# A change to a kernel

A Trainium2 kernel in raw Bass. Each change is traced through the code before it is run; then its result is given, and at the end why.

## The inputs

The reference program's inputs, by name, type and shape:

~~~text
L0_attn_x: float32 [8, 512, 256]
L0_attn_log_A_real: float32 [256, 64]
L0_attn_A_imag: float32 [256, 64]
L0_attn_C_re: float32 [256, 64]
L0_attn_C_im: float32 [256, 64]
L0_attn_log_dt: float32 [256]
L0_attn_D: float32 [256]
L0_attn_ln_w: float32 [256]
L0_attn_ln_b: float32 [256]
L0_ffn_ln_g: float32 [256]
L0_ffn_ln_b: float32 [256]
L0_ffn_rW: float32 [256, 8]
L0_ffn_rb: float32 [8]
L0_ffn_W1: float32 [8, 256, 512]
L0_ffn_b1: float32 [8, 512]
L0_ffn_W2: float32 [8, 512, 256]
L0_ffn_b2: float32 [8, 256]
~~~

## The kernel

This version passes the check below. Parts that the changes do not touch are left out, as marked.

~~~python
import concourse.bass as bass
from concourse import mybir
from concourse.alu_op_type import AluOpType as ALU
F32 = mybir.dt.float32
F32R = mybir.dt.float32r
BF16 = mybir.dt.bfloat16
I32 = mybir.dt.int32
U32 = mybir.dt.uint32
ACT = mybir.ActivationFunctionType
AX = mybir.AxisListType
P = 128
B, T, H, N = 8, 512, 256, 64
E, F = 8, 512
EPS = 1e-5
KT = T // P
QN, PN = 32, 16
SLOTS = QN + 2 * PN
REGION = B * T + P
LAG = 3
# ... lines 20 to 26 left out
KB = 1024
# ... lines 28 to 30 left out
        self.eng, self.sem, self.n = eng, sem, 0
# ... lines 32 to 37 left out
def program(nc, x, fwd_tab, inv_tab, lag_tab, slot_scale, slot_off, ident_in, upper_in, tile_tab, lar, aim, cre, cim,
            ldt, d_skip, ln_w, ln_b, ffn_g, ffn_b, r_w, r_b, w1, b1, w2, b2, out, dbg=None):
    sems = {}
    def sem(name):
        if name not in sems:
            sems[name] = nc.alloc_semaphore(name)
        return sems[name]
# ... lines 45 to 52 stand in the diff
    zn += [at(f"zn{i}", [P, 4, W], F32, o0 + 4 * (i - 2) * 4 * W) for i in (2, 3)]
    xn = at("xn", [P, 4, H], F32, o0)
    pm = [at(f"pm{i}", [P, 2, 2, H], F32, o0 + (4 + 4 * i) * KB) for i in range(2)]
# ... lines 56 to 62 stand in the diff
    o = at("o", [P, 4, H], F32, o0 + 58 * KB)
    dl = at("dl", [P, 4, H], F32, o0 + 62 * KB)
    zt = at("zt", [P, 2, T], F32, o0 + 66 * KB)
    lwb = at("lwb", [P, 2, H], F32, o0 + 70 * KB)
    k_sb = at("k_sb", [P, 64 * QN], F32, o0 + 44 * KB)
    kh = at("kh", [P, 2, T], F32, o0 + 54 * KB)
# ... lines 69 to 76 stand in the diff
    ident = at("ident", [P, P], F32, c0)
    upper = at("upper", [P, 2, P], BF16, c0 + 512)
    upper_f = at("upper_f", [P, 2, P], F32, o0 + 58 * KB)
    sc = at("sc", [P, SLOTS], F32, c0 + 1024)
    so = at("so", [P, SLOTS], F32, c0 + 1280)
    dtv = at("dtv", [P, 2, 2], F32, c0 + 1536)
    st = at("st", [P, 4, 4, 6], F32, c0 + 5568)
    mv = [at(f"mv{i}", [P, 4, 2], F32, c0 + 1664 + 32 * i) for i in range(4)]
    sd = at("sd", [P, 4, 4], F32, c0 + 1792)
    eps = at("eps", [P, 2], F32, c0 + 1856)
    rs = at("rs", [P, 4, 8], F32, c0 + 1920)
# ... lines 88 to 108 left out
    d_rep = at("d_rep", [P, H], F32, o0 + 72 * KB)
# ... lines 110 to 116 left out
    b2r = at("b2r", [P, E, H], F32, o0 + 16 * KB)
    z_in = [at(f"z_in{i}", [P, W], F32, o0 + 24 * KB + 1056 * i) for i in range(2)]
    z_f = at("z_f", [P, 2, P], F32, o0 + 27 * KB)
    b1r = at("b1r", [P, E, F], F32, o0 + 28 * KB)
    y_sb = [at(f"y_sb{i}", [P, H], F32, o0 + (44 + i) * KB) for i in range(2)]
    hb = at("hb", [P, F], F32, o0 + 46 * KB)
    z_hl = [at(f"z_hl{i}", [P, 2, 2, P], F32R, o0 + (53 + 2 * i) * KB) for i in range(2)]
    hg = [at(f"hg{i}", [P, F], F32, o0 + (57 + 2 * i) * KB) for i in range(2)]
    h_hl = [at(f"h_hl{i}", [P, 2, 4, P], F32R, o0 + (61 + 4 * i) * KB) for i in range(2)]
    m0 = o0 + 48 * KB
# ... lines 127 to 136 left out
    cmp_t = at("cmp_t", [P, TILES + 1, E], F32, o0 + 57 * KB)
    cmp_n = at("cmp_n", [P, TILES + 1, E], F32, o0 + 60 * KB)
    tf = at("tf", [P, 3, TILES + 1], F32, o0 + 63 * KB)
    iot = at("iot", [P, 2, TILES + 1], F32, o0 + 65 * KB)
# ... lines 141 to 143 left out
    def bank(n, w=1):
        return psum[:, 512 * n:512 * (n + w)]
    fw = [[bank(2 * i + c).rearrange("p (k h) -> p k h", k=2) for c in range(2)] for i in range(2)]
    iv = [bank(4 + c) for c in range(2)]
    tp = [bank(6), bank(7)]
    tp_last = [bank(0), bank(1)]
    ps_z = [bank(7 * i)[:, 0:256].rearrange("p (k t) -> p k t", k=2) for i in range(2)]
    ps_h = [bank(1 + i) for i in range(2)]
    ps_t = [bank(3 + i).rearrange("p (k t) -> p k t", k=4) for i in range(2)]
    ps_y = [bank(5 + i)[:, 0:H] for i in range(2)]
    def w_at(e, c, at_, n):
        return ws[:, bass.ds(e, 1), c, at_:at_ + n].rearrange("p a n -> p (a n)")
    k_dram = nc.dram_tensor("k_dram", [4, PN, 64 * QN], F32, kind="Internal").ap()
# ... lines 157 to 163 left out
    def steps(step):
        for n in range(-1, B + LAG):
            step(n)
    def gate(eng):
        eng.sem_inc(sem(f"gate_{eng.engine.name}"), 1)
    class Row:
        def __init__(self, n, k):
            self.b, self.live, self.par = n + k, 0 <= n + k < B, (n + k) % 2
        def first(self, n=1):
            return self.b < n
# ... lines 174 to 192 left out
    def route(b):
        return tp_last if b == B - 1 else tp
# ... lines 195 to 204 left out
    with nc.Block() as block:
        @block.sync
        def _(sp):
# ... lines 208 to 211 left out
            sp.dma_start(ident[:, :], ident_in).then_inc(sem("in_modes"), 16)
            sp.dma_start(so[:, :], slot_off).then_inc(sem("in_slots"), 16)
            sp.dma_start(sc[:, :], slot_scale).then_inc(sem("in_slots"), 16)
# ... lines 215 to 221 stand in the diff
            sp.dma_start(gb[:, 0, :], ffn_g.rearrange("(t p) -> p t", p=P),
                         allow_slow_non_contiguous=True).then_inc(sem("in_small"), 16)
            sp.dma_start(gb[:, 1, :], ffn_b.rearrange("(t p) -> p t", p=P),
                         allow_slow_non_contiguous=True).then_inc(sem("in_small"), 16)
# ... lines 226 to 244 stand in the diff
                    sp.wait_ge(sem("x1_ready"), b + 1)
                    sp.dma_start(x1_dram[:, b], xs[b][:, :, :]).then_inc(sem("x1_stored"), 16)
                sp.wait_ge(sem("x1_stored"), 16 * hi)
# ... lines 248 to 300 left out
                sp.wait_ge(sem("m_out"), n + 1)
                sp.dma_start(out[:, B - 1 - n], acc[:, n]).then_inc(sem("stored"), 16)
            sp.wait_ge(sem("stored"), 16 * B)
# ... lines 304 to 309 stand in the diff
            act.wait_ge(sem("k_ua"), 1)
            nc.scalar.activation(sm[:, 1], quant[:, 1, :, 0, :], ACT.Tanh, scale=0.5).then_inc(sem("k_tanh"), 1)
            act.wait_ge(sem("k_half"), 1)
            nc.scalar.activation(sm[:, 4:6], sm[:, 2:4], ACT.Sin, scale=TURN).then_inc(sem("k_trig"), 1)
            act.wait_ge(sem("k_tr"), 1)
            nc.scalar.copy(qt[:, 0:2], bank(0).rearrange("p (q h) -> p q h", q=2)).then_inc(sem("k_qt"), 1)
            act.wait_ge(sem("k_qt"), 1)
            act.wait_ge(sem("in_slots"), 32)
            for q in range(QN):
                last = nc.scalar.activation(v[:, q], qt[:, 0], ACT.Identity, bias=so[:, 0:1], scale=float(q))
# ... lines 320 to 330 stand in the diff
                    nc.scalar.copy(k_sb[32 * j:32 * j + PN, :],
                                   psum[32 * j:32 * j + PN, 4 * 512:8 * 512]).then_inc(sem("k_evac"), 1)
# ... lines 333 to 354 stand in the diff
            def step(n):
# ... lines 356 to 362 stand in the diff
                    if not tail.first():
                        act.wait_ge(sem("lg_mm"), tail.b)
# ... lines 365 to 378 stand in the diff
                    if not cur.first():
                        act.wait_ge(sem("x1_ready"), cur.b)
                    for k in range(4):
                        last = nc.scalar.activation(dl[:, k], o[:, k], ACT.Identity, bias=rs[:, 1, 4 + k:5 + k],
                                                    scale=rs[:, 1, k:k + 1])
                    last.then_inc(sem("dl_ready"), 1)
                if inv.live:
                    act.wait_ge(sem("inv_mm"), inv.b + 1)
                    if not inv.first():
                        act.wait_ge(sem("r_ready"), inv.b)
                    nc.scalar.copy(s_sb[:, :, :], iv[1].rearrange("p (j h) -> p j h", j=2)).then_inc(sem("s_copied"), 1)
                if mid.live:
                    sigma(mid, 3)
# ... lines 392 to 394 left out
                    elif mid.b == 6:
                        act.wait_ge(sem("fwd_mm"), 2 * B)
                    for k in range(4):
                        last = nc.scalar.activation(zn[buf(mid.b)][:, k, 0:H], xs[mid.b][:, k],
                                                    ACT.Identity, bias=rs[:, 3, 4 + k:5 + k], scale=rs[:, 3, k:k + 1])
# ... lines 400 to 409 stand in the diff
            split_high(E - 1)
            act.wait_ge(sem("wsm_sub"), 1)
            nc.scalar.activation(wsm[:, :, :, :], wsm[:, :, :, :], ACT.Exp).then_inc(sem("wsm_exp"), 1)
            def part(i, par, u):
                t, q = i + 2, par
                if live(t):
# ... lines 416 to 418 left out
                    for k in range(2):
                        last = nc.scalar.activation(z_f[:, k], ps_z[q][:, k], ACT.Identity, bias=gb[:, 1, k:k + 1],
                                                    scale=gb[:, 0, k:k + 1])
                    last.then_inc(sem("zf_ready"), 1)
                t, q = i, par
                if live(t):
# ... lines 425 to 427 left out
                    nc.scalar.copy(h_hl[q][:, 0], ps_t[q]).then_inc(sem("h_high"), 1)
# ... lines 429 to 435 left out
            def base(n):
                b = back(n)
                for k in range(4):
                    last = nc.scalar.activation(acc[:, bass.ds(n, 1), k].rearrange("p a h -> p (a h)"),
                                                x1m[:, bass.ds(b, 1), k].rearrange("p a h -> p (a h)"), ACT.Identity,
                                                bias=rsm[:, 1, bass.ds(b, 1), k], scale=rsm[:, 0, bass.ds(b, 1), k])
                last.then_inc(sem("m_base"), 1)
            def close(b, par):
                act.wait_ge(sem("m_var"), b + 1)
                nc.scalar.activation(rm[:, par, 0, :], mvm[par][:, :, 1], ACT.Sqrt, bias=eps[:, 0:1]).then_inc(sem("m_sd"), 1)
                act.wait_ge(sem("m_rs"), b + 1)
                for k in range(4):
                    row = acc[:, bass.ds(b, 1), k].rearrange("p a h -> p (a h)")
                    last = nc.scalar.activation(row, row, ACT.Identity,
                                                bias=rm[:, par, 2, k:k + 1], scale=rm[:, par, 1, k:k + 1])
# ... lines 451 to 470 left out
        def _(dve):
            seq = Seq(dve, sem("dve_seq"))
            V = nc.vector
            def do(ins, fill=iter(())):
                seq.inc(ins)
                for other in fill:
                    other()
                    break
                seq.wait()
            def stats(src, slot):
                for k in range(4):
                    last = V.bn_stats(st[:, slot, k, :], src(k))
                do(last)
                for k in range(4):
                    last = V.bn_aggr(mv[slot][:, k, :], st[:, slot, k, :])
                last.then_inc(sem(f"var{slot}"), 1)
            V.memset(eps[:, 0:1], EPS)
            V.memset(eps[:, 1:2], EPS * EPS).then_inc(sem("one"), 1)
# ... lines 489 to 505 left out
            V.tensor_tensor(sm[:, 2:4], sm[:, 2:4], sm2[:, 0:2], ALU.subtract).then_inc(sem("k_half"), 1)
# ... lines 507 to 514 left out
            ere, eim, nre, nim = sm2[:, 6], sm2[:, 7], sm2[:, 8], sm2[:, 9]
# ... lines 516 to 525 left out
            do(V.tensor_tensor(nre, t1, t2, ALU.subtract))
# ... lines 527 to 535 left out
            do(V.tensor_tensor(t1, t1, t2, ALU.subtract))
# ... lines 537 to 544 left out
            G1, G2 = QN, QN + PN
            dve.wait_ge(sem("k_qt"), 1)
            dve.wait_ge(sem("in_slots"), 32)
            def turns(g):
                for p in range(PN):
                    last = V.tensor_scalar(v[:, g + p], qt[:, 0], float(QN * p), so[:, g:g + 1], ALU.mult, ALU.add)
                do(last)
            def whole(g, i):
                V.tensor_scalar(kr[i][:, :, :], v[:, g:g + PN], ROUND, ROUND, ALU.add,
                                ALU.subtract).then_inc(sem(f"k_round{g}"), 1)
            def fraction(g, i):
                dve.wait_ge(sem(f"k_round{g}"), 1)
                V.tensor_tensor(v[:, g:g + PN], v[:, g:g + PN], kr[i][:, :, :], ALU.subtract).then_inc(sem(f"k_frac{g}"), 1)
            def wide(q, hs=slice(0, H)):
                return qt[:, q, hs].unsqueeze(1).to_broadcast([P, PN, hs.stop - hs.start])
            turns(G2)
            whole(G2, 1)
            turns(G1)
            whole(G1, 0)
            fraction(G1, 0)
            dve.wait_ge(sem("k_tr"), 2)
            V.tensor_copy(qt[:, 2:4], bank(1).rearrange("p (q h) -> p q h", q=2)).then_inc(sem("k_qt"), 1)
            dve.wait_ge(sem("k_frac%d" % G1), 1)
# ... lines 568 to 570 left out
            dve.wait_ge(sem("k_frac%d" % G2), 1)
            dve.wait_ge(sem("k_turned"), 2)
            whole(PN, 1)
            fraction(PN, 1)
            dve.wait_ge(sem("k_qt"), 2)
            dve.wait_ge(sem("k_sin"), SINES.index(G1) + 1)
# ... lines 577 to 592 stand in the diff
                    dve.wait_ge(sem("yf_ready"), 2 * n - 2)
                if not row.first(2):
                    dve.wait_ge(sem("inv_mm"), row.b - 1)
                re, im = fw[u]
                ks = slice(2 * u, 2 * u + 2)
                V.tensor_tensor(yf[par][:, 0, ks], re, kf[:, 0, ks], ALU.mult)
                V.tensor_tensor(tmp[u][:, 0], im, kf[:, 1, ks], ALU.mult)
                V.tensor_tensor(yf[par][:, 1, ks], re, kf[:, 1, ks], ALU.mult)
                V.tensor_tensor(tmp[u][:, 1], im, kf[:, 0, ks], ALU.mult).then_inc(sem("mult_done"), 1)
# ... lines 602 to 607 stand in the diff
            def choose(row, fill):
                dve.wait_ge(sem("lg_mm"), row.b + 1)
                do(V.tensor_tensor(lgs[:, :, :], route(row.b)[1][:, 0:32].rearrange("p (k e) -> p k e", k=4),
                                   rb_sb[:, :].unsqueeze(1).to_broadcast([P, 4, E]), ALU.add), fill)
# ... lines 612 to 618 left out
                for c in range(2):
                    last = V.tensor_tensor(oh[:, c], iota8[:, 0].unsqueeze(1).to_broadcast([P, 4, E]),
                                           mif[:, c].unsqueeze(2).to_broadcast([P, 4, E]), ALU.is_equal)
                do(last)
                V.tensor_tensor(mask[:, :, :], oh[:, 0], oh[:, 1], ALU.add).then_inc(sem("mask_ready"), 1)
            def place(row):
                dve.wait_ge(sem("rank_mm"), row.b + 1)
                V.tensor_reduce(msum[:, :], mask[:, :, :].rearrange("p t e -> p e t"), AX.X, ALU.add)
                do(V.tensor_tensor(posf[:, :, :], route(row.b)[1][:, 64:96].rearrange("p (t e) -> p t e", t=4),
                                   iota8[:, 1].unsqueeze(1).to_broadcast([P, 4, E]), ALU.add))
# ... lines 629 to 634 left out
                if not row.first(2):
# ... lines 636 to 639 left out
            def step(n):
                new, nxt, cur, mid, tail = (Row(n, k) for k in (2, 1, -1, -2, -LAG))
                if cur.live:
                    dve.wait_ge(sem("s_copied"), cur.b + 1)
                    c = iv[0].rearrange("p (j h) -> p j h", j=2)
                    V.tensor_tensor(r[:, 0:2], c, s_sb[:, :, :], ALU.add)
# ... lines 646 to 652 stand in the diff
                if nxt.live:
# ... lines 654 to 665 stand in the diff
                    for k in range(4):
                        last = V.scalar_tensor_tensor(o[:, k], r[:, k], mv[2][:, k, 0:1], lwb[:, 0], ALU.subtract,
                                                      ALU.mult)
                    last.then_inc(sem("o_norm"), 1)
                    dve.wait_ge(sem("o_norm"), cur.b + 1)
                    for k in range(4):
                        last = V.scalar_tensor_tensor(o[:, k], o[:, k], rs[:, 2, k:k + 1], lwb[:, 1], ALU.mult, ALU.add)
                    do(last)
                    stats(lambda k: o[:, k], 1)
                if nxt.live:
                    mult(nxt, 1)
                if cur.live:
                    do(inverse(cur, 1))
                    V.scalar_tensor_tensor(rs[:, 1, 4:8], mv[1][:, :, 0], -1.0, rs[:, 1, 0:4], ALU.mult,
                                           ALU.mult).then_inc(sem("st_o"), 1)
                def mid_statistics():
                    for k in range(4):
                        last = V.bn_aggr(mv[3][:, k, :], st[:, 3, k, :])
                    last.then_inc(sem("var3"), 1)
                def mid_scales():
                    if not mid.first():
                        dve.wait_ge(sem("zn_ready"), mid.b)
                    do(inverse(mid, 3))
                    V.tensor_copy(stat1[:, mid.b], mv[3][:, :, :].rearrange("p k c -> p c k"))
                    V.scalar_tensor_tensor(rs[:, 3, 4:8], mv[3][:, :, 0], -1.0, rs[:, 3, 0:4], ALU.mult,
                                           ALU.mult).then_inc(sem("st_x1"), 1)
                fill = []
                if mid.live:
                    dve.wait_ge(sem("x1_ready"), mid.b + 1)
                    fill = [lambda k=k: V.bn_stats(st[:, 3, k, :], xs[mid.b][:, k]) for k in range(4)]
# ... lines 696 to 708 left out
                    place(tail)
                    if fill:
                        mid_scales()
# ... lines 712 to 723 stand in the diff
            do(V.tensor_copy(cnt[:, 0], tp[1][:, 0:E]))
            V.memset(zpad[:, 0:H], 0.0)
            V.memset(zpad[:, H + 1:W], -1.0)
            V.tensor_scalar(zpad[:, H:H + 1], tok[:, 0, 0:1], 1.0 / (4 * B), float(TRASH), ALU.mult, ALU.add)
# ... lines 728 to 731 left out
            do(V.tensor_scalar(cnt[:, 1], cnt[:, 1], ROUND, ROUND, ALU.add, ALU.subtract))
            dve.wait_ge(sem("in_e"), 32)
            do(V.tensor_tensor(tri[:, :, :], tri[:, :, :], cnt[:, 1].unsqueeze(1).to_broadcast([P, E, E]), ALU.mult))
            do(V.tensor_reduce(cnt[:, 2], tri[:, :, :], AX.X, ALU.add))
            NT = TILES + 1
            do(V.tensor_tensor(cmp_t[:, :, :], cnt[:, 2].unsqueeze(1).to_broadcast([P, NT, E]),
                               iot[:, 0].unsqueeze(2).to_broadcast([P, NT, E]), ALU.is_le))
            do(V.tensor_tensor(cmp_n[:, :, :], cmp_t[:, :, :], cnt[:, 1].unsqueeze(1).to_broadcast([P, NT, E]), ALU.mult))
            V.tensor_reduce(tf[:, 0], cmp_t[:, :, :], AX.X, ALU.add)
            do(V.tensor_reduce(tf[:, 1], cmp_n[:, :, :], AX.X, ALU.add))
            V.tensor_scalar(tab[:, 1], tf[0:1, 0], float(E - 1), None, ALU.min)
            V.tensor_scalar(tab_e[:, :], tf[:, 0], float(E - 1), None, ALU.min)
            do(V.scalar_tensor_tensor(tf[:, 2], tf[:, 0], float(REGION), iot[:, 1], ALU.mult, ALU.add))
            do(V.scalar_tensor_tensor(tf[0:1, 0], tf[0:1, 1], -float(P), tf[0:1, 2], ALU.mult, ALU.add))
# ... lines 746 to 748 left out
            V.tensor_tensor(wsm[:, :, :, :], mx_all[:, :, :, :], mx_all[:, :, :, 0:1].to_broadcast([P, B, 4, E]),
                            ALU.subtract).then_inc(sem("wsm_sub"), 1)
# ... lines 751 to 767 left out
            def part(i, par, u):
                t, q = i + 2, par
                if live(t):
                    dve.wait_ge(sem(f"z_in{q}"), (t - q) * 8 + 16)
                    V.tensor_scalar(flag[:, :], z_in[q][:, H + 1:W], tab_e[:, bass.ds(t, 1)], float(B * T),
# ... lines 773 to 781 left out
                    V.tensor_tensor(z_hl[q][:, 1], z_f[:, :, :], z_hl[q][:, 0].bitcast(F32),
                                    ALU.subtract).then_inc(sem("z_split"), 1)
# ... lines 784 to 792 left out
                if live(t):
                    dve.wait_ge(sem("h_high"), t + 1)
                    V.tensor_tensor(h_hl[q][:, 1], ps_t[q], h_hl[q][:, 0].bitcast(F32),
                                    ALU.subtract).then_inc(sem("h_split"), 1)
# ... lines 797 to 829 left out
            def scale(b, par):
# ... lines 831 to 836 left out
            with dve.Fori(0, B // 2 - 1) as j:
                mix(j * 2 + 1, 1)
                scale(j * 2, 0)
                mix(j * 2 + 2, 0)
                scale(j * 2 + 1, 1)
            mix(B - 1, 1)
            scale(B - 2, 0)
            scale(B - 1, 1)
        @block.gpsimd
        def _(pool):
            G = nc.gpsimd
# ... lines 848 to 860 stand in the diff
                            ALU.mult).then_inc(sem("k_g2"), 1)
            pool.wait_ge(sem("k_sin"), SINES.index(PN) + 1)
# ... lines 863 to 869 stand in the diff
                ks = slice(2 * u, 2 * u + 2)
                G.tensor_tensor(yf[par][:, 0, ks], yf[par][:, 0, ks], tmp[u][:, 0],
# ... lines 872 to 877 stand in the diff
            def step(n):
# ... lines 879 to 890 stand in the diff
                    pool.wait_ge(sem("dl_ready"), cur.b + 1)
                    G.tensor_tensor(xs[cur.b][:, :, :], xs[cur.b][:, :, :], dl[:, :, :], ALU.add).then_inc(sem("x1_ready"), 1)
                for e in LOW_POOL.get(n, ()):
                    split_low(e)
                if tail.live:
                    pool.wait_ge(sem("pos_ready"), tail.b + 1)
                    pool.wait_ge(sem("zn_ready"), tail.b + 1)
                    for c in range(2):
                        for k in range(4):
# ... lines 900 to 906 stand in the diff
            def scatter_y(t, q):
                pool.wait_ge(sem("y_ready"), t + 1)
                if not early(t):
# ... lines 910 to 917 left out
            def mix(n, par):
# ... lines 919 to 921 left out
                G.tensor_tensor(row, row, w.unsqueeze(2).to_broadcast([P, 4, H]), ALU.mult).then_inc(sem("m_first"), 1)
            def add(n):
                pool.wait_ge(sem("m_fin"), n + 1)
                row = acc[:, bass.ds(n, 1)]
                G.tensor_tensor(row, row, x1m[:, bass.ds(back(n), 1)], ALU.add).then_inc(sem("m_out"), 1)
# ... lines 927 to 941 left out
        def _(pe):
            TE = nc.tensor
            for q in range(4):
                if q % 2 == 0:
                    pe.wait_ge(sem("k_quant" if q else "k_ua"), 1)
                for ht in range(2):
                    last = TE.transpose(bank(0, 2)[:, q * H + ht * P:q * H + ht * P + P],
                                        quant[:, q, ht].rearrange("p d n -> p (d n)"), ident[:, :])
                if q % 2:
                    last.then_inc(sem("k_tr"), 1)
            for ht in range(2):
                pe.wait_ge(sem("k_pf"), ht + 1)
                pe.wait_ge(sem("k_qf"), ht + 1)
                for hh in range(P):
                    j, i = 2 * ht + hh // 64, hh % 64
# ... lines 957 to 978 stand in the diff
                if not row.first():
                    pe.wait_ge(sem("mult_done"), n - 1)
                for c in range(2):
                    for k in range(2):
                        kt = 2 * u + k
                        for t in range(2):
# ... lines 985 to 991 stand in the diff
                for c in range(2):
                    for k in range(KT):
                        last = TE.matmul(iv[c][:, j * H:(j + 1) * H], it[:, c, k, j * P:(j + 1) * P],
                                         yf[row.par][:, c, k], start=k == 0, stop=k == KT - 1)
                if j == 1:
                    last.then_inc(sem("inv_mm"), 1)
            def turn(row):
# ... lines 999 to 1001 left out
                for k in range(2):
                    for q in range(4):
                        last = TE.transpose(route(row.b)[k][:, q * P:(q + 1) * P],
                                            zn[buf(row.b)][:, q, k * P:(k + 1) * P], ident[:, :])
# ... lines 1006 to 1016 stand in the diff
                if tail.live:
                    pe.wait_ge(sem("zt_ready"), 2 * tail.b + 2)
                    for q in range(4):
                        for k in range(2):
                            last = TE.matmul(route(tail.b)[1][:, q * E:(q + 1) * E], zt[:, k, q * P:(q + 1) * P], rw_sb[:, k, :],
                                             start=k == 0, stop=k == 1)
                    last.then_inc(sem("lg_mm"), 1)
                if cur.live:
                    inverse(cur, 1)
                if n == B + 1:
                    turn(Row(n, -2))
                if tail.live:
                    pe.wait_ge(sem("mask_ready"), tail.b + 1)
                    rank = route(tail.b)[1][:, 64:96]
                    m = mask[:, :, :].rearrange("p t e -> p (t e)")
                    TE.matmul(rank, upper[:, 0, :], m, start=True, stop=False)
                    for q in range(1, 4):
                        TE.matmul(rank[:, q * E:4 * E], upper[:, 1, :], m[:, 0:(4 - q) * E], start=False, stop=False)
                    if not tail.first():
                        pe.wait_ge(sem("carry_ready"), tail.b)
# ... lines 1037 to 1043 stand in the diff
            TE.matmul(tp[1][:, 0:E], upper[:, 1, :], carry_b[:, :], start=True, stop=True).then_inc(sem("cnt_mm"), 1)
            def part(i, par, u):
                e1 = expert(pe, i + 1, u + 1) if live(i + 1) else 0
                e2 = expert(pe, i - 1, u - 1) if live(i - 1) else 0
                t, q = i + 2, par
                if live(t):
# ... lines 1050 to 1052 left out
                    for k in range(2):
                        last = TE.transpose(ps_z[q][:, k], z_in[q][:, k * P:(k + 1) * P], ident[:, :])
                    last.then_inc(sem("tz_mm"), 1)
                t, q = i + 1, 1 - par
                if live(t):
# ... lines 1058 to 1063 left out
                    for k in range(2):
                        for a, c in ((0, 0), (0, 1), (1, 0)):
                            last = TE.matmul(ps_h[q], z_hl[q][:, a, k], w_at(e1, c, k * F, F), start=n == 0, stop=n == 5)
# ... lines 1067 to 1069 left out
                if live(t):
# ... lines 1071 to 1073 left out
                    for k in range(4):
                        last = TE.transpose(ps_t[q][:, k], hg[q][:, k * P:(k + 1) * P], ident[:, :])
                    last.then_inc(sem("th_mm"), 1)
                t, q = i - 1, 1 - par
                if live(t):
# ... lines 1079 to 1082 left out
                    for k in range(4):
                        for a, c in ((0, 0), (0, 1), (1, 0)):
                            last = TE.matmul(ps_y[q], h_hl[q][:, a, k], w_at(e2, c, 1024 + k * H, H), start=n == 0, stop=n == 11)
# ... lines 1086 to 1089 left out
MAGS = (QN, 0, PN)
SINES = (QN + PN, QN, 0, PN)
# ... lines 1092 to 1094 left out
USES = ("st_x", "st_o", "o_norm", "st_x1")
def consts():
# ... lines 1097 to 1101 left out
    fwd = f.reshape(2, 2, P, T).transpose(2, 0, 1, 3)
    inv = (f / T).transpose(0, 2, 1).reshape(2, KT, P, T // 2).transpose(2, 0, 1, 3)
# ... lines 1104 to 1106 left out
    lag = g.reshape(2, KT, P, KT, P).transpose(2, 1, 0, 3, 4).reshape(P, KT, 2 * KT, P)
    s = np.concatenate([np.arange(QN), QN * np.arange(PN), QN * np.arange(PN)])
    scale = np.broadcast_to(s, (P, SLOTS))
    off = np.zeros((P, SLOTS))
    off[:N, :QN], off[N:, :QN] = .25, 0
# ... lines 1112 to 1140 left out
~~~

## The check

Each version is built for the chip and then run in the instruction-level simulator with its race detector on. The run must end, and the outputs must be finite and agree with the reference within bounds. A version can fail by a data race, a semaphore race, a deadlock, NaN or inf, wrong values, a read of memory that it has not written, or a refusal by the build. The simulator fills memory that was never written with NaN and refuses most reads of bytes that still belong to an earlier tile. The race detector takes semaphore waits and drains, with what follows from them, as order. Queue order serves between TensorE's matmuls and transposes, except in the row-tile case below; on another engine it does not order a compute instruction's write after an earlier compute instruction's read, whatever the distance. It also counts as data races, when nothing orders them, two engines on one PSUM bank and 32-partition quadrant, reads included; two matmuls from different row tiles of one tiling mode into one bank and quadrant; and two Pool instructions in which different Q7 cores both read or both write the same 16 partitions, the cores being counted from each operand's start partition. A wait on an engine's compute instruction covers its earlier compute instructions. Most reads of SBUF or PSUM bytes last written under another tensor's name are refused, padding included.

## Change 1, to the kernel above

~~~diff
--- before.py
+++ after.py
@@ -45,8 +45,10 @@
     def at(name, shape, dt, off):
         return nc.alloc_sbuf_tensor_at(name, shape, dt, offset=BASE + off)
     v = at("v", [P, SLOTS, H], F32, 0)
-    mag = at("mag", [P, QN + PN, H], F32, 64 * KB)
-    xs = [at(f"xs{b}", [P, 4, H], F32, k * KB) for b, k in enumerate((88, 92, 80, 84, 96, 100, 112, 116))]
+    mag_p = at("mag_p", [P, PN, H], F32, 64 * KB)
+    mag_q = at("mag_q", [P, QN, H], F32, 96 * KB)
+    mag = {QN: mag_p[:, :, :], 0: mag_q[:, 0:PN], PN: mag_q[:, PN:QN]}
+    xs = [at(f"xs{b}", [P, 4, H], F32, k * KB) for b, k in enumerate((80, 84, 88, 92, 96, 100, 112, 116))]
     kf = at("kf", [P, 2, KT, H], F32, 104 * KB)
     zn = [at(f"zn{i}", [P, 4, W], F32, 120 * KB + 4 * i * 4 * W) for i in range(2)]
     o0 = 128 * KB + 64
@@ -56,7 +58,7 @@
     ft = at("ft", [P, 2, 2, T], F32, o0 + 12 * KB)
     it = at("it", [P, 2, KT, 2 * P], F32, o0 + 20 * KB)
     yf = [at(f"yf{i}", [P, 2, KT, H], F32, o0 + (28 + 8 * i) * KB) for i in range(2)]
-    lag = at("lag", [P, KT, 2 * KT, P], F32, o0 + 28 * KB)
+    lag = at("lag", [P, KT, 2 * KT, P], F32, 64 * KB)
     tmp = [at(f"tmp{i}", [P, 2, 2, H], F32, o0 + (44 + 4 * i) * KB) for i in range(2)]
     s_sb = at("s_sb", [P, 2, H], F32, o0 + 52 * KB)
     r = at("r", [P, 4, H], F32, o0 + 54 * KB)
@@ -69,8 +71,8 @@
     k_t = at("k_t", [P, KT, H], F32, o0 + 58 * KB)
     sm = at("sm", [P, 8, 2, N], F32, o0 + 62 * KB)
     quant = at("quant", [P, 4, 2, 2, N], F32, o0 + 66 * KB)
-    sm2 = at("sm2", [P, 14, 2, N], F32, 112 * KB)
-    kr = [at(f"kr{i}", [P, PN, H], F32, k) for i, k in enumerate((112 * KB, o0 + 12 * KB))]
+    sm2 = at("sm2", [P, 14, 2, N], F32, 80 * KB)
+    kr = [at(f"kr{i}", [P, PN, H], F32, k) for i, k in enumerate((80 * KB, o0 + 12 * KB))]
     qt = at("qt", [P, 4, H], F32, o0 + 0 * KB)
     raw = at("raw", [P, 4, 2, N], F32, o0 + 4 * KB)
     c0 = o0 + 73 * KB
@@ -215,7 +217,6 @@
             sp.dma_start(raw[:, 2], hn(cre)).then_inc(sem("in_coef"), 16)
             sp.dma_start(raw[:, 3], hn(cim)).then_inc(sem("in_coef"), 16)
             sp.dma_start(upper_f[:, :, :], upper_in).then_inc(sem("in_upper"), 16)
-            sp.dma_start(lag[:, :, :, :], lag_tab).then_inc(sem("in_lag"), 16)
             sp.dma_start(d_rep[:, :], rep(d_skip)).then_inc(sem("in_small"), 16)
             sp.dma_start(lwb[:, 0, :], rep(ln_w)).then_inc(sem("in_small"), 16)
             sp.dma_start(lwb[:, 1, :], rep(ln_b)).then_inc(sem("in_small"), 16)
@@ -226,19 +227,26 @@
             sp.dma_start(rw_sb[:, :, :], r_w.rearrange("(t p) e -> p t e", p=P)).then_inc(sem("in_small"), 16)
             sp.dma_start(rb_sb[:, :], rep(r_b)).then_inc(sem("in_small"), 16)
             sp.dma_start(tok[:, :, :], tile_tab[:, TAB:].rearrange("p (b k) -> p b k", b=B)).then_inc(sem("in_small"), 16)
+            sp.wait_ge(sem("k_frac0"), 1)
+            for b in (0, 1):
+                sp.dma_start(xs[b][:, :, :], x[:, b]).then_inc(sem("in_x"), 16)
             sp.wait_ge(sem(f"k_frac{PN}"), 1)
             sp.wait_ge(sem(f"k_frac{QN + PN}"), 1)
             sp.dma_start(ft[:, :, :, :], fwd_tab).then_inc(sem("in_tab"), 16)
             sp.dma_start(it[:, :, :, :], inv_tab).then_inc(sem("in_tab"), 16)
+            for b in (2, 3):
+                sp.dma_start(xs[b][:, :, :], x[:, b]).then_inc(sem("in_x2"), 16)
             sp.wait_ge(sem("k_pf"), 2)
+            sp.dma_start(lag[:, :, :, :], lag_tab).then_inc(sem("in_lag"), 16)
             sp.wait_ge(sem("k_qf"), 2)
-            for b in range(B):
-                if b == 2:
-                    sp.wait_ge(sem("k_in0"), 32)
-                    sp.wait_ge(sem("k_in1"), 32)
-                sp.dma_start(xs[b][:, :, :], x[:, b]).then_inc(sem("in_x" if b < 2 else "in_x2"), 16)
+            sp.wait_ge(sem("k_in0"), 32)
+            sp.wait_ge(sem("k_in1"), 32)
+            for b in range(4, B):
+                sp.dma_start(xs[b][:, :, :], x[:, b]).then_inc(sem("in_x2"), 16)
             sp.wait_ge(sem("k_mm"), 2)
             for e in range(5):
+                if e == 4:
+                    sp.wait_ge(sem("kf_mm"), 2)
                 load_expert(sp, e)
             def store_x1(lo, hi):
                 for b in range(lo, hi):
@@ -304,6 +312,20 @@
         @block.scalar
         def _(act):
             seq = Seq(act, sem("act_seq"))
+            def sigma(row, slot):
+                act.wait_ge(sem(f"var{slot}"), row.b + 1)
+                if not row.first():
+                    act.wait_ge(sem(USES[slot]), row.b)
+                nc.scalar.activation(sd[:, slot, :], mv[slot][:, :, 1], ACT.Sqrt, bias=eps[:, slot // 3:slot // 3 + 1],
+                                     scale=1.0 + EPS if slot == 3 else 1.0).then_inc(sem(f"sd{slot}"), 1)
+            def normalise(new):
+                act.wait_ge(sem("st_x"), new.b + 1)
+                if not new.first():
+                    act.wait_ge(sem("pm_ready"), 2 * new.b)
+                for k in range(4):
+                    last = nc.scalar.activation(xn[:, k], xs[new.b][:, k], ACT.Identity, bias=rs[:, 0, 4 + k:5 + k],
+                                                scale=rs[:, 0, k:k + 1])
+                last.then_inc(sem("xn_ready"), 1)
             act.wait_ge(sem("in_modes"), 64)
             nc.scalar.activation(dtv[:, 1, :], dtv[:, 0, :], ACT.Exp)
             nc.scalar.activation(sm[:, 0], raw[:, 0], ACT.Exp).then_inc(sem("k_exp"), 1)
@@ -320,11 +342,19 @@
                 if q % PN == PN - 1:
                     last.then_inc(sem("k_turned"), 1)
             for u, g in enumerate(MAGS):
-                act.wait_ge(sem("k_aq"), u + 1)
-                nc.scalar.activation(mag[:, g:g + PN], mag[:, g:g + PN], ACT.Exp).then_inc(sem("k_mag"), 1)
+                if g == 0:
+                    for q in range(PN):
+                        last = nc.scalar.activation(mag_q[:, q], qt[:, 1], ACT.Exp, scale=float(q))
+                else:
+                    act.wait_ge(sem("k_aq"), 1 + u // 2)
+                    last = nc.scalar.activation(mag[g], mag[g], ACT.Exp)
+                last.then_inc(sem("k_mag"), 1)
             for g in SINES:
                 act.wait_ge(sem(f"k_frac{g}"), 1)
                 nc.scalar.activation(v[:, g:g + PN], v[:, g:g + PN], ACT.Sin, scale=TURN).then_inc(sem("k_sin"), 1)
+            act.wait_ge(sem("one"), 1)
+            sigma(Row(-2, 2), 0)
+            normalise(Row(-2, 2))
             for ht in range(2):
                 act.wait_ge(sem("k_mm"), ht + 1)
                 for j in (2 * ht, 2 * ht + 1):
@@ -333,22 +363,19 @@
                 act.wait_ge(sem("k_evac"), 2 * ht + 2)
                 for j in (2 * ht, 2 * ht + 1):
                     act.dma_start(k_dram[j], k_sb[32 * j:32 * j + PN, :]).then_inc(sem(f"k_out{ht}"), 16)
+            sigma(Row(-1, 2), 0)
+            normalise(Row(-1, 2))
             for ht in range(2):
                 act.wait_ge(sem(f"k_out{ht}"), 32)
                 for j in (2 * ht, 2 * ht + 1):
                     act.dma_start(kh[64 * (j % 2):64 * (j % 2) + 64, ht, :].rearrange("h (p q) -> h p q", p=PN),
                                   k_dram[j].rearrange("p (h q) -> h p q", q=QN)).then_inc(sem(f"k_in{ht}"), 16)
             act.wait_ge(sem("upper_set"), 1)
+            act.wait_ge(sem("in_small"), 128)
             for ht in range(2):
                 act.wait_ge(sem("kt_mm"), ht + 1)
                 nc.scalar.copy(k_t[:, :, ht * P:ht * P + P],
-                               bank(ht).rearrange("p (l h) -> p l h", l=KT)).then_inc(sem("kt_evac"), 1)
-            def sigma(row, slot):
-                act.wait_ge(sem(f"var{slot}"), row.b + 1)
-                if not row.first():
-                    act.wait_ge(sem(USES[slot]), row.b)
-                nc.scalar.activation(sd[:, slot, :], mv[slot][:, :, 1], ACT.Sqrt, bias=eps[:, slot // 3:slot // 3 + 1],
-                                     scale=1.0 + EPS if slot == 3 else 1.0).then_inc(sem(f"sd{slot}"), 1)
+                               tp[ht].rearrange("p (l h) -> p l h", l=KT)).then_inc(sem("kt_evac"), 1)
             def split_high(e):
                 act.wait_ge(sem(f"in_w{e}"), 32)
                 nc.scalar.copy(ws[:, e, 0], w_raw[e][:, :]).then_inc(sem("w_high"), 1)
@@ -356,7 +383,7 @@
                 new, inv, cur, mid, tail = (Row(n, k) for k in (2, 0, -1, -2, -LAG))
                 if cur.live:
                     sigma(cur, 2)
-                if new.live:
+                if new.live and new.b > 1:
                     sigma(new, 0)
                 if tail.live:
                     act.wait_ge(sem("zt_mm"), tail.b + 1)
@@ -365,14 +392,8 @@
                     for k in range(2):
                         nc.scalar.activation(zt[:, k, :], route(tail.b)[k], ACT.Identity, bias=gb[:, 1, k:k + 1],
                                              scale=gb[:, 0, k:k + 1]).then_inc(sem("zt_ready"), 1)
-                if new.live:
-                    act.wait_ge(sem("st_x"), new.b + 1)
-                    if not new.first():
-                        act.wait_ge(sem("pm_ready"), 2 * new.b)
-                    for k in range(4):
-                        last = nc.scalar.activation(xn[:, k], xs[new.b][:, k], ACT.Identity, bias=rs[:, 0, 4 + k:5 + k],
-                                                    scale=rs[:, 0, k:k + 1])
-                    last.then_inc(sem("xn_ready"), 1)
+                if new.live and new.b > 1:
+                    normalise(new)
                 if cur.live:
                     sigma(cur, 1)
                     act.wait_ge(sem("st_o"), cur.b + 1)
@@ -400,10 +421,10 @@
                     last.then_inc(sem("zn_ready"), 1)
                 for e in HIGH.get(n, ()):
                     split_high(e)
-            act.wait_ge(sem("in_small"), 128)
-            step(-2)
-            act.wait_ge(sem("kf_mm"), 1)
-            nc.scalar.copy(kf[:, 1], bank(4, 2).rearrange("p (k h) -> p k h", k=KT)).then_inc(sem("kf_ready"), 1)
+            for u in range(2):
+                act.wait_ge(sem("kf_mm"), u + 1)
+                nc.scalar.copy(kf[:, 1, 2 * u:2 * u + 2],
+                               bank(6 + u).rearrange("p (k h) -> p k h", k=2)).then_inc(sem(f"kf_ready{u}"), 1)
             steps(step)
             act.wait_ge(sem("pad_set"), 1)
             nc.scalar.activation(rsm[:, 0], stat1[:, :, 1, :], ACT.Sqrt, bias=eps[:, 0:1]).then_inc(sem("rsm_sd"), 1)
@@ -577,16 +598,22 @@
             do(V.tensor_tensor(v[:, G1:G2], v[:, G1:G2], wide(2), ALU.mult))
             dve.wait_ge(sem("k_sin"), SINES.index(0) + 1)
             dve.wait_ge(sem("k_mag"), MAGS.index(0) + 1)
-            V.tensor_tensor(v[:, 0:PN], v[:, 0:PN], mag[:, 0:PN], ALU.mult)
+            V.tensor_tensor(v[:, 0:PN], v[:, 0:PN], mag[0], ALU.mult)
             dve.wait_ge(sem("k_g2"), 1)
             do(V.tensor_tensor(v[:, G1:G2], v[:, G1:G2], v[:, G2:SLOTS], ALU.add))
             dve.wait_ge(sem("k_mag"), MAGS.index(G1) + 1)
             for ht in range(2):
                 hs = slice(ht * P, ht * P + P)
-                V.tensor_tensor(v[:, G1:G2, hs], v[:, G1:G2, hs], mag[:, G1:G2, hs], ALU.mult).then_inc(sem("k_pf"), 1)
+                V.tensor_tensor(v[:, G1:G2, hs], v[:, G1:G2, hs], mag_p[:, :, hs], ALU.mult).then_inc(sem("k_pf"), 1)
             dve.wait_ge(sem("in_upper"), 16)
             V.tensor_copy(upper[:, :, :], upper_f[:, :, :]).then_inc(sem("upper_set"), 1)
             def mult(row, u):
+                if row.first():
+                    dve.wait_ge(sem("kf_mm"), u + 1)
+                    for k in range(2):
+                        last = V.tensor_tensor(kf[:, 0, 2 * u + k], bank(4 + u)[:, k * H:(k + 1) * H], d_rep[:, :], ALU.add)
+                    last.then_inc(sem(f"kf_ready{u}"), 1)
+                    dve.wait_ge(sem(f"kf_ready{u}"), 2)
                 n, par = row.b * 2 + u, row.par
                 dve.wait_ge(sem("fwd_mm"), n + 1)
                 if not row.first():
@@ -602,6 +629,12 @@
             def inverse(row, slot):
                 dve.wait_ge(sem(f"sd{slot}"), row.b + 1)
                 return V.reciprocal(rs[:, slot, 0:4], sd[:, slot, :])
+            def scales(new):
+                if not new.first():
+                    dve.wait_ge(sem("xn_ready"), new.b)
+                do(inverse(new, 0))
+                V.scalar_tensor_tensor(rs[:, 0, 4:8], mv[0][:, :, 0], -1.0, rs[:, 0, 0:4], ALU.mult,
+                                       ALU.mult).then_inc(sem("st_x"), 1)
             def split_low(e):
                 dve.wait_ge(sem("w_high"), e + 1)
                 V.tensor_tensor(ws[:, e, 1], w_raw[e][:, :], ws[:, e, 0].bitcast(F32), ALU.subtract).then_inc(sem("w_low"), 1)
@@ -646,7 +679,7 @@
                     V.tensor_tensor(r[:, 2:4], c, s_sb[:, :, :], ALU.subtract).then_inc(sem("r_ready"), 1)
                     dve.wait_ge(sem("r_ready"), cur.b + 1)
                     stats(lambda k: r[:, k], 2)
-                if new.live:
+                if new.live and new.b > 1:
                     if new.b == 2:
                         dve.wait_ge(sem("in_x2"), 96)
                     stats(lambda k: xs[new.b][:, k], 0)
@@ -654,12 +687,8 @@
                     mult(nxt, 0)
                 if cur.live:
                     seq.inc(inverse(cur, 2))
-                if new.live:
-                    if not new.first():
-                        dve.wait_ge(sem("xn_ready"), new.b)
-                    do(inverse(new, 0))
-                    V.scalar_tensor_tensor(rs[:, 0, 4:8], mv[0][:, :, 0], -1.0, rs[:, 0, 0:4], ALU.mult,
-                                           ALU.mult).then_inc(sem("st_x"), 1)
+                if new.live and new.b > 1:
+                    scales(new)
                 if cur.live:
                     if not cur.first():
                         dve.wait_ge(sem("dl_ready"), cur.b)
@@ -712,12 +741,9 @@
             dve.wait_ge(sem("in_small"), 128)
             seq.inc(V.tensor_scalar(d_rep[:, :], d_rep[:, :], 1.0, None, ALU.add))
             dve.wait_ge(sem("in_x"), 32)
-            step(-2)
-            dve.wait_ge(sem("kf_mm"), 1)
-            for k in range(KT):
-                last = V.tensor_tensor(kf[:, 0, k], bank(2, 2)[:, k * H:(k + 1) * H], d_rep[:, :], ALU.add)
-            last.then_inc(sem("kf_ready"), 1)
-            dve.wait_ge(sem("kf_ready"), 2)
+            for n in (-2, -1):
+                stats(lambda k: xs[n + 2][:, k], 0)
+                scales(Row(n, 2))
             steps(step)
             dve.wait_ge(sem("zn_ready"), B)
             dve.wait_ge(sem("cnt_mm"), 1)
@@ -848,13 +874,12 @@
             G2 = QN + PN
             pool.wait_ge(sem("k_qt"), 1)
             pool.wait_ge(sem("in_slots"), 32)
-            for g in MAGS:
-                G.tensor_tensor(mag[:, g:g + PN], qt[:, 1].unsqueeze(1).to_broadcast([P, PN, H]),
+            for g in (QN, PN):
+                G.tensor_tensor(mag[g], qt[:, 1].unsqueeze(1).to_broadcast([P, PN, H]),
                                 sc[:, g:g + PN].unsqueeze(2).to_broadcast([P, PN, H]), ALU.mult).then_inc(sem("k_aq"), 1)
-                if g == MAGS[0]:
-                    pool.wait_ge(sem(f"k_round{G2}"), 1)
-                    G.tensor_tensor(v[:, G2:SLOTS], v[:, G2:SLOTS], kr[1][:, :, :],
-                                    ALU.subtract).then_inc(sem(f"k_frac{G2}"), 1)
+            pool.wait_ge(sem(f"k_round{G2}"), 1)
+            G.tensor_tensor(v[:, G2:SLOTS], v[:, G2:SLOTS], kr[1][:, :, :],
+                            ALU.subtract).then_inc(sem(f"k_frac{G2}"), 1)
             pool.wait_ge(sem("k_sin"), SINES.index(G2) + 1)
             pool.wait_ge(sem("k_qt"), 2)
             G.tensor_tensor(v[:, G2:SLOTS], v[:, G2:SLOTS], qt[:, 3].unsqueeze(1).to_broadcast([P, PN, H]),
@@ -863,7 +888,7 @@
             pool.wait_ge(sem("k_mag"), MAGS.index(PN) + 1)
             for ht in range(2):
                 hs = slice(ht * P, ht * P + P)
-                G.tensor_tensor(v[:, PN:QN, hs], v[:, PN:QN, hs], mag[:, PN:QN, hs], ALU.mult).then_inc(sem("k_qf"), 1)
+                G.tensor_tensor(v[:, PN:QN, hs], v[:, PN:QN, hs], mag_q[:, PN:QN, hs], ALU.mult).then_inc(sem("k_qf"), 1)
             def combine(row, u):
                 n, par = row.b * 2 + u, row.par
                 pool.wait_ge(sem("mult_done"), n + 1)
@@ -872,6 +897,12 @@
                                 ALU.subtract).then_inc(sem("yf_ready"), 1)
                 G.tensor_tensor(yf[par][:, 1, ks], yf[par][:, 1, ks], tmp[u][:, 1],
                                 ALU.add).then_inc(sem("yf_ready"), 1)
+            def fold(new):
+                pool.wait_ge(sem("xn_ready"), new.b + 1)
+                if not new.first(2):
+                    pool.wait_ge(sem("fwd_mm"), 2 * (new.b - 1))
+                G.tensor_tensor(pm[new.par][:, 0], xn[:, 0:2], xn[:, 2:4], ALU.add).then_inc(sem("pm_ready"), 1)
+                G.tensor_tensor(pm[new.par][:, 1], xn[:, 0:2], xn[:, 2:4], ALU.subtract).then_inc(sem("pm_ready"), 1)
             def split_low(e):
                 pool.wait_ge(sem("w_high"), e + 1)
                 G.tensor_tensor(ws[:, e, 1], w_raw[e][:, :], ws[:, e, 0].bitcast(F32), ALU.subtract).then_inc(sem("w_low"), 1)
@@ -879,12 +910,8 @@
                 new, nxt, cur, tail = (Row(n, k) for k in (2, 1, -1, -LAG))
                 if nxt.live:
                     combine(nxt, 0)
-                if new.live:
-                    pool.wait_ge(sem("xn_ready"), new.b + 1)
-                    if not new.first(2):
-                        pool.wait_ge(sem("fwd_mm"), 2 * (new.b - 1))
-                    G.tensor_tensor(pm[new.par][:, 0], xn[:, 0:2], xn[:, 2:4], ALU.add).then_inc(sem("pm_ready"), 1)
-                    G.tensor_tensor(pm[new.par][:, 1], xn[:, 0:2], xn[:, 2:4], ALU.subtract).then_inc(sem("pm_ready"), 1)
+                if new.live and new.b > 1:
+                    fold(new)
                 if nxt.live:
                     combine(nxt, 1)
                 if cur.live:
@@ -900,7 +927,8 @@
                             pool.indirect_dma_start(
                                 z_rows, bass.IndirectOffsetOnAxis(ap=pos[tail.par][:, c, k:k + 1], axis=0),
                                 zn[buf(tail.b)][:, k], None).then_inc(sem(f"scattered{buf(tail.b)}"), 16)
-            step(-2)
+            fold(Row(-2, 2))
+            fold(Row(-1, 2))
             steps(step)
             for e in LOW_POOL[B + LAG]:
                 split_low(e)
@@ -957,22 +985,6 @@
                     last = TE.matmul(psum[32 * j:32 * j + PN, 2048 + i * QN:2048 + (i + 1) * QN],
                                      v[:, QN:QN + PN, ht * P + hh], v[:, 0:QN, ht * P + hh], start=True, stop=True)
                 last.then_inc(sem("k_mm"), 1)
-            for ht in range(2):
-                pe.wait_ge(sem(f"k_in{ht}"), 32)
-                for l in range(KT):
-                    last = TE.transpose(bank(ht)[:, l * P:(l + 1) * P], kh[:, ht, l * P:(l + 1) * P], ident[:, :])
-                last.then_inc(sem("kt_mm"), 1)
-            pe.wait_ge(sem("in_lag"), 16)
-            pe.wait_ge(sem("k_evac"), 4)
-            for ht in range(2):
-                pe.wait_ge(sem("kt_evac"), ht + 1)
-                for g in range(2 * KT):
-                    for l in range(KT):
-                        last = TE.matmul(bank(2, 4)[:, g * H + ht * P:g * H + ht * P + P], lag[:, l, g, :],
-                                         k_t[:, l, ht * P:ht * P + P], start=l == 0, stop=l == KT - 1)
-            last.then_inc(sem("kf_mm"), 1)
-            pe.wait_ge(sem("in_tab"), 32)
-            pe.wait_ge(sem("kf_ready"), 2)
             def fwd(row, u):
                 n = row.b * 2 + u
                 pe.wait_ge(sem("pm_ready"), 2 * row.b + 2)
@@ -985,7 +997,28 @@
                             last = TE.matmul(fw[u][c][:, k], ft[:, c, t, kt * P:(kt + 1) * P], pm[row.par][:, c, t],
                                              start=t == 0, stop=t == 1)
                 last.then_inc(sem("fwd_mm"), 1)
+            pe.wait_ge(sem("in_tab"), 32)
+            fwd(Row(-1, 1), 0)
+            fwd(Row(-1, 1), 1)
+            pe.wait_ge(sem("k_evac"), 4)
+            for ht in range(2):
+                pe.wait_ge(sem(f"k_in{ht}"), 32)
+                for l in range(KT):
+                    last = TE.transpose(tp[ht][:, l * P:(l + 1) * P], kh[:, ht, l * P:(l + 1) * P], ident[:, :])
+                last.then_inc(sem("kt_mm"), 1)
+            pe.wait_ge(sem("in_lag"), 16)
+            pe.wait_ge(sem("kt_evac"), 2)
+            for u, ht in ((0, 0), (0, 1), (1, 0), (1, 1)):
+                for g in (2 * u, 2 * u + 1, KT + 2 * u, KT + 2 * u + 1):
+                    for l in range(KT):
+                        last = TE.matmul(bank(4, 4)[:, g * H + ht * P:g * H + ht * P + P], lag[:, l, g, :],
+                                         k_t[:, l, ht * P:ht * P + P], start=l == 0, stop=l == KT - 1)
+                if ht:
+                    last.then_inc(sem("kf_mm"), 1)
             def inverse(row, j):
+                if row.first():
+                    for u in range(2):
+                        pe.wait_ge(sem(f"kf_ready{u}"), 2)
                 pe.wait_ge(sem("yf_ready"), 4 * row.b + 4)
                 if not row.first():
                     pe.wait_ge(sem("r_ready"), row.b)
@@ -1006,11 +1039,11 @@
                 last.then_inc(sem("zt_mm"), 1)
             def step(n):
                 nxt, cur, tail = Row(n, 1), Row(n, 0), Row(n, -LAG)
-                if nxt.live:
+                if nxt.live and nxt.b:
                     fwd(nxt, 0)
                 if tail.live and tail.b < B - 1:
                     turn(tail)
-                if nxt.live:
+                if nxt.live and nxt.b:
                     fwd(nxt, 1)
                 if cur.live:
                     inverse(cur, 0)
@@ -1037,7 +1070,6 @@
                     TE.matmul(rank.rearrange("p (t e) -> p t e", t=4), upper[:, 1, :],
                               carry_b[:, :].unsqueeze(1).to_broadcast([P, 4, E]), start=False,
                               stop=True).then_inc(sem("rank_mm"), 1)
-            step(-2)
             steps(step)
             pe.wait_ge(sem("pos_ready"), B)
             pe.wait_ge(sem("carry_ready"), B)
~~~

### Trace

**Step 1. The hunks, in order.**
- Layout: `mag` splits into `mag_p` (64–80 KB) and `mag_q` (96–128 KB). `xs` is permuted, `lag` moves to 64 KB, and `sm2` and `kr[0]` move to 80 KB.
- Sync queue: xs0/xs1 load after `k_frac0`, xs2/xs3 after the tables, lag after `k_pf`. Expert 4 waits for `kf_mm` 2.
- Scalar: `sigma` and `normalise` are hoisted, and rows 0 and 1 run inside the setup. One Exp group reads `qt[:, 1]` directly. `k_t` is evacuated from `tp`, `kf` per half from banks 6 and 7.
- Vector: `scales` is hoisted, and `mult` on the first row builds `kf[:, 0]` from bank 4+u.
- Pool: two `k_aq` products instead of three; `fold` is hoisted.
- Tensor: row 0's `fwd` comes before the kernel transform, which moves to banks 4–7. `step(-2)` goes on all four engines.

**Step 2. SBUF map.** A [P, 1, H] F32 slot is 1 KB.
- `v` is 0–64, `mag_p` 64–80, `kr[0]` 80–96, `mag_q` 96–128.
- `sm2` is 14·2·64·4 = 7168 bytes, 80–87.
- `lag` is 4·8·128·4 = 16 KB, 64–80.
- xs0–3 fill 80–96, xs4/5 96–104, `kf` 104–112, xs6/7 112–120; zn0 starts at 120.
- `o0` is 128 KB + 64, so `mag_q` stops below it.

The live ranges that now meet are `kr[0]`/xs0–3, `mag_p`/lag and `mag_q`/(xs4–7, kf, zn).

**Step 3. Does x land on a live `kr[0]`?** Vector does `whole(G1, 0)` and `fraction(G1, 0)`, then waits for `k_frac32`. The group-0 lines are left out, but that wait, the kr1 use by `whole(PN, 1)` and the `k_frac0` name fit kr[0] for group 0. Sync waits for `k_frac0`, and a wait covers earlier Vector instructions, so G1's read is covered too. `sm2` shares its start with kr[0] as before, so kr[0]'s write already had to follow its readers.

**Step 4. Lag, late x and experts.** The last readers of `mag_p` are the two multiplies that increment `k_pf`; lag is issued after `k_pf` ≥ 2. The `mag_q[:, 0:PN]` read by `v[:, 0:PN]` precedes those on Vector, so `k_pf` covers it. Pool's reads of `mag_q[:, PN:QN]` end with `k_qf` = 2, for which Sync waits before xs4. `in_x2` totals 2 + 4 loads = 96, as `dve.wait_ge(sem("in_x2"), 96)` asks. Where `ws` and `w_raw` sit is left out. The wait of expert 4 for `kf_mm` 2 follows lag's last read.

**Step 5. The Exp groups.** MAGS is (32, 0, 16). For u=0 Scalar waits for `k_aq` 1 (`mag_p`), u=1 reads only `qt[:, 1]`, and u=2 waits for `k_aq` 1 + 2//2 = 2, Pool's second product. `k_mag` reaches 1, 2, 3 in MAGS order. The scales 0..15 equal slots 0..15 of `s`. Scalar's own `k_qt` wait precedes the read of `qt[:, 1]`.

**Step 6. `xn` over `qt`.** Both start at `o0` and span 4 KB. `normalise` of row 0 now runs early; can its write meet a reader of qt? On Scalar, queue order does not order that write after Scalar's own reads. The write waits for `st_x` ≥ 1. Before that increment Vector has waited for `k_turned` 2 (Scalar's qt[0] reads), `k_mag` 2 (the qt[1] Exps) and `k_g2` 1 (Pool's qt[3] product, with its earlier qt[1] reads). Vector's own reads are followed by completed `do` waits. Each reader is ordered. `pm[0]` over `raw` follows through `xn_ready`.

**Step 7. Two rows of statistics back to back.** Row 0: four `bn_stats`, `do`, four `bn_aggr` incrementing `var0`; Scalar's sigma; `scales` waits for `sd0` 1, and its last op reads `mv[0]` and increments `st_x`. Row 1 rewrites `st` after that `sd0` wait, which itself follows the aggregates. It rewrites `mv[0]` after its own `do`, whose wait covers the earlier op on `mv[0]`. Sigma of row 1 waits for `st_x` 1 before reusing `sd`. `scales` of row 1 waits for `xn_ready` 1 before touching `rs[:, 0]`. `normalise` of row 1 waits for `pm_ready` 2, so Pool has read xn. `eps` is closed by the wait on `one`.

**Step 8. Is there a cycle?** Scalar blocks on `st_x` 1 before evacuating `k_mm`. Vector reaches it needing `k_sin`, `k_mag`, `k_g2`, `in_x`, `in_small` and `in_upper`, none produced after Scalar's block. PE's `fwd` of row 0 needs `pm_ready` 2 and `in_tab` 32; Sync issues the tables after `k_frac16` and `k_frac48`. Scalar's second `normalise` needs `pm_ready` 2 from Pool's first `fold`, which needs `xn_ready` 1. Sync's wait for `kf_mm` 2 follows all x and lag loads, and nothing before `kf_mm` needs an expert. The chain ends.

**Step 9. PSUM.** Row 0's `fwd` writes banks 0–3. Earlier readers of banks 0 and 1 (Scalar's and Vector's `k_qt` copies) precede `st_x`, hence `pm_ready`. The kh transposes go into banks 6 and 7 after `k_evac` 4. The lag matmuls wait for `kt_evac` 2.

For u=0, g = 0, 1, 4, 5 fill banks 4 and 6 for both ht, then `kf_mm` = 1; u=1 fills 5 and 7. Meanwhile Vector reads 4 and Scalar 6. The PSUM page of the Trainium skill says accesses to different banks run clean, and that a `first_mm` clears bits only, so finished groups in a bank keep their data; each group finishes l=0..3 before the next starts.

**Step 10. Handover to the loop.** `kf_ready{u}` gets one increment from Scalar and one from Vector, and every waiter asks for 2. PE's `inverse(0, j)` waits for both before writing banks 4 and 5. The first `turn`, into 6 and 7, comes later on PE. Vector's `d_rep` addition is completed by the `do` waits in `stats`. In PE's `step(-1)` row 0 is skipped by `nxt.b`, so `fwd_mm` counts 1, 2 once. At `step(0)` row 1 waits for `mult_done` 1 and `pm_ready` 4, which `fold(Row(-1, 2))` supplies. Row 2 uses `var0` 3, `st_x` 2 and `pm_ready` 4: counts continue.

**Step 11. Removed `step(-2)`.** At n=-2 only `new` is live, and its work is hoisted. `HIGH` and `LOW_POOL` entries at -2 would be dropped; those tables are left out, and the printed lines show no such key. `in_small` still precedes Scalar's `gb` use, and its eight loads give 128.

**Step 12. Weighing.** No fault was found. The riskiest new access is the early `xn` write over `qt`, closed by `act.wait_ge(sem("st_x"), new.b + 1)` with Vector's waits on `k_turned`, `k_mag` and `k_g2` before it. The residue is the unprinted layout and tables. The forecast is a pass.

Verdict before the run: it passes the check (chance of passing: 86 in 100).

### Result

The version passed the check.

## Why change 1 passed

A near version failed with a data race:

~~~text
RaceCondition: Single-core race (core 0)
WRITE(yf0_70) without proper synchronization with prior op READ(lag_72) which is PE instruction #321, but this WRITE is only synchronized with PE instructions through #320.
Prior Instruction I-4280 :  PE Matmult out=[dt.float32@psum_set+2560:[[4096, 128], [1, 128]]] in=[dt.float32@k_t_83_set:[[1024, 128], [1, 128]], dt.float32@lag_72_set+256:[[4096, 128], [1, 128]]] start_tensor_calc=True stop_tensor_calc=False tile_size=(128, 128) tile_position=(0, 0) 
[cut]
~~~

From that version to this one:

~~~diff
--- before.py
+++ after.py
@@ -59,5 +59,5 @@
     it = at("it", [P, 2, KT, 2 * P], F32, o0 + 20 * KB)
     yf = [at(f"yf{i}", [P, 2, KT, H], F32, o0 + (28 + 8 * i) * KB) for i in range(2)]
-    lag = at("lag", [P, KT, 2 * KT, P], F32, o0 + 28 * KB)
+    lag = at("lag", [P, KT, 2 * KT, P], F32, 64 * KB)
     tmp = [at(f"tmp{i}", [P, 2, 2, H], F32, o0 + (44 + 4 * i) * KB) for i in range(2)]
     s_sb = at("s_sb", [P, 2, H], F32, o0 + 52 * KB)
@@ -218,5 +218,4 @@
             sp.dma_start(raw[:, 3], hn(cim)).then_inc(sem("in_coef"), 16)
             sp.dma_start(upper_f[:, :, :], upper_in).then_inc(sem("in_upper"), 16)
-            sp.dma_start(lag[:, :, :, :], lag_tab).then_inc(sem("in_lag"), 16)
             sp.dma_start(d_rep[:, :], rep(d_skip)).then_inc(sem("in_small"), 16)
             sp.dma_start(lwb[:, 0, :], rep(ln_w)).then_inc(sem("in_small"), 16)
@@ -239,4 +238,5 @@
                 sp.dma_start(xs[b][:, :, :], x[:, b]).then_inc(sem("in_x2"), 16)
             sp.wait_ge(sem("k_pf"), 2)
+            sp.dma_start(lag[:, :, :, :], lag_tab).then_inc(sem("in_lag"), 16)
             sp.wait_ge(sem("k_qf"), 2)
             sp.wait_ge(sem("k_in0"), 32)
@@ -246,4 +246,6 @@
             sp.wait_ge(sem("k_mm"), 2)
             for e in range(5):
+                if e == 4:
+                    sp.wait_ge(sem("kf_mm"), 2)
                 load_expert(sp, e)
             def store_x1(lo, hi):
~~~

The easiest place to break is Vector's early start on row 0. `mult` now opens with `dve.wait_ge(sem("kf_mm"), u + 1)`, so for u=0 it waits for 1. That increment comes after g = 0, 1, 4, 5, while Tensor still has g = 2, 3, 6, 7 to multiply, each reading `lag`. `mult` then writes `yf[0]`.

The line that keeps this right is `lag = at("lag", [P, KT, 2 * KT, P], F32, 64 * KB)`. `lag` now takes `mag_p`'s bytes, and the load after `sp.wait_ge(sem("k_pf"), 2)` follows the last `mag_p` reads.

The near version kept `lag` at `o0 + 28 * KB`. Its 16 KB cover both 8 KB `yf` buffers. The message names the pair: a write of `yf0_70` against a read of `lag_72` by PE instruction #321, with order only through #320. The printed operands, `psum_set+2560` and `lag_72+256`, are bank 5 and g=2, l=0: the first matmul of the second half.

In the kernel before the change that address was safe, because `kf_mm` was incremented once, after all the lag matmuls, and Vector waited for it before `steps(step)`.

The rule is the checker's: a wait on an engine's compute instruction covers that instruction and the earlier compute instructions on that engine, not later ones.

On a chip. No chip run of this version is shown, and a pass in the simulator leaves that open.

The trace in hindsight. The forecast was right, but the trace did not isolate the deciding place. Step 9 split the matmuls correctly (g = 0, 1, 4, 5, then `kf_mm` = 1) and asked only about PSUM banks. It did not ask what SBUF the second half still reads while `mult` writes `yf[0]`. Steps 2 and 4 held the other half: `lag` at 64–80 KB, loaded after `k_pf` 2.

Step 2's list of meeting ranges is incomplete; step 6 adds `xn` over `qt`.

Step 3 on `kr[0]`, step 4 on `ws` and `w_raw`, and step 11 on `HIGH` and `LOW_POOL` rested on left-out lines. The pass settles those doubts for this check only.

To carry over. When one completion signal is split so that a consumer starts after the first half, check every buffer the second half still reads against every address the consumer writes, SBUF aliases as well as PSUM banks.
